# A change to a kernel

A Trainium2 kernel in raw Bass. Each change is traced through the code before it is run; then its result is given, and at the end why.

## The inputs

From the reference program:

~~~python
kernel_name = 'mk_xattn_ffn_d2_seqx_r8_9cd1f1'
~~~

The reference program's inputs, by name, type and shape:

~~~text
x: float32 [4, 512, 128]
ctx_1024: float32 [4, 154, 128]
mask_BxS2_bf1: bool [4, 154]
L0_xattn_Wq: float32 [128, 128]
L0_xattn_bq: float32 [128]
L0_xattn_Wk: float32 [128, 128]
L0_xattn_bk: float32 [128]
L0_xattn_Wv: float32 [128, 128]
L0_xattn_bv: float32 [128]
L0_xattn_Wo: float32 [128, 128]
L0_xattn_bo: float32 [128]
L0_ffn_W1: float32 [8, 128, 512]
L0_ffn_b1: float32 [8, 512]
L0_ffn_W2: float32 [8, 512, 128]
L0_ffn_b2: float32 [8, 128]
L0_ffn_Wr: float32 [128, 8]
L0_ffn_br: float32 [8]
L1_xattn_Wk1: float32 [128, 128]
L1_xattn_Wq1: float32 [128, 128]
L1_xattn_Wv1: float32 [128, 128]
L1_xattn_Wk2: float32 [128, 128]
L1_xattn_Wq2: float32 [128, 128]
L1_xattn_Wv2: float32 [128, 128]
L1_xattn_W1: float32 [128, 128]
L1_xattn_b1: float32 [128]
L1_xattn_W2: float32 [128, 128]
L1_xattn_b2: float32 [128]
L1_xattn_gamma: float32 [128]
L1_xattn_beta: float32 [128]
L1_ffn_gate_weight: float32 [32, 128]
L1_ffn_e_score_correction_bias: float32 [32]
L1_ffn_experts_gate_up: float32 [32, 128, 128]
L1_ffn_experts_down: float32 [32, 128, 64]
L1_ffn_shared_gate_w: float32 [128, 128]
L1_ffn_shared_up_w: float32 [128, 128]
L1_ffn_shared_down_w: float32 [128, 128]
~~~

## The kernel

This version passes the check below. Parts that the changes do not touch are left out, as marked.

~~~python
from contextlib import ExitStack
import numpy as np
import concourse.bass as bass
from concourse import mybir
F32 = mybir.dt.float32
F32R = mybir.dt.float32r
U8 = mybir.dt.uint8
ALU = mybir.AluOpType
ACT = mybir.ActivationFunctionType
AX = mybir.AxisListType
P = 128
NB, S, D = 4, 512, 128
NT = S // P
LK = 154
LT = LK - P
TP = 32
KW = P + TP
NH, HD = 16, 8
NG, HG = 4, 4
E0, H0 = 8, 512
NC0 = E0 * H0 // P
E1, I1 = 32, 64
NP1 = E1 * I1 // P
GRP, GS, TOPG, TOPK = 8, 4, 4, 6
CPAD = P + HG * TP
MASK_FILL = -1.0e8
BIG = 3.0e38
VB = 32
EARLY = [("w_k", P, P), ("w_v", P, P), ("w_q", P, P), ("ident", P, P), ("valid", P, 2), ("wo", P, 2 * P),
         ("wr", P, E0), ("b1T", P, NC0), ("b2dup", 2 * E0, P), ("pick0", 2 * E0, E0)]
LATE = [(n, P, P) for n in ("w_k1", "w_q1", "w_v1", "w_k2", "w_q2", "w_v2", "w_f1", "w_f2", "trimask")]
LATE += [("wgate", P, E1), ("b1f", P, 1), ("pick1", 2 * E1, E1)]
EARLY_ROWS = [("row_bk", 1, P), ("row_bv", 1, P), ("row_bq", 1, P), ("row_bo", 1, P), ("row_br", 1, E0)]
LATE_ROWS = [("row_b2f", 1, P), ("row_gamma", 1, P), ("row_beta", 1, P), ("row_gb", 1, E1)]
def width(pack):
    return sum(columns for _, _, columns in pack)
def f32r_parts(v):
    def rnd(u):
        m, e = np.frexp(np.float64(u))
        return float(np.ldexp(np.round(m * 4096.0) / 4096.0, e))
    hi = rnd(v)
    return hi, rnd(float(v) - hi)
def by_time(*parts):
    heads = [[next(p), k, p] for k, p in enumerate(parts)]
    while heads:
        head = min(heads, key=lambda h: h[:2])
        yield head[0]
        time = next(head[2], None)
        if time is None:
            heads.remove(head)
        else:
            assert time >= head[0]
            head[0] = time
def merged(*stages):
    for _ in by_time(*stages):
        pass
class Signal:
    def __init__(self, sem, per, first=0):
        self.sem, self.per, self.first = sem, per, first
    def at(self, b, k):
        return self.first + b * self.per + k
    def then(self):
        return Signal(self.sem, self.per, self.at(NB, 0))
GROUP = 7
A_FIRST = 16
LEAD = {"load": (-16, -29), "masks": (-8.05, -23), "stats": (-12.6, -24.1), "norm": (-9, -21), "sum": (-1.2, -22.2),
        "k": (-11.5, -18.8), "k32": (-9.5, -17), "kn": (-7.9, -16.6), "xT": (-8, -19), "xT32": (-7.1, -18.4), "q": (-6.4, -17.2),
        "q32": (-4.4, -9.9), "kt0": (-4.5, -11.8), "ks0": (-3.8, -10.9), "kt1": (-4.2, 2.6), "ks1": (0.5, 3.1),
        "kst0": (2, -9), "kst1": (2.5, 5.2), "v": (-4, 2.2), "v32": (-2.1, 4.2), "vt": (4.2, 4.6), "vm": (5, 5.8)}
B_CHUNK = [1.6, 2.1, 2.1, 2.1]
B_START = [A_FIRST + NB * NG * GROUP + GROUP + 4]
for step in B_CHUNK:
    B_START.append(B_START[-1] + NC0 * step)
C_STEP = [1.75, 1.75, 1.75, 1.9]
C_START = [B_START[b + 1] + 8 for b in range(NB)]
D_CHUNK = [2.8, 2.6, 2.4, 2.4]
D_START = [B_START[NB] + 1]
for step in D_CHUNK:
    D_START.append(D_START[-1] + (NP1 + 1) * step)
def group_time(b, g):
    return A_FIRST + GROUP * (NG * b + g)
def lead_time(b, name):
    return group_time(b, 0) + LEAD[name][min(b, 1)]
def score_time(b, g):
    return group_time(b, g) + GROUP
def chunk_time(b, c):
    return B_START[b] + B_CHUNK[b] * c
def self_time(b, t):
    return C_START[b] + C_STEP[b] * t
def unit_time(b, n):
    return D_START[b] + D_CHUNK[b] * n
def prepare0_time(b):
    return chunk_time(b - 1, 14) if b else group_time(3, 0) + 5.1
def prepare1_time(b):
    return unit_time(b - 1, 5) if b else chunk_time(NB - 1, 12)
PREPARE0 = [(6.3, 8.2, 9.9, 12.7, 13.6, 14, 19.7, 22), (2.8, 5.2, 7.5, 9.5, 7, 12, 14, 16.5)]
def build_program(nc, a):
    ctx = ExitStack()
    def sb(name, shape, dt=F32):
        return ctx.enter_context(nc.sbuf_tensor(name, shape, dt))
    def sig(name, per):
        return Signal(ctx.enter_context(nc.semaphore(name)), per)
    small, full = {}, {}
    def packed(name, pack, broadcast=False):
        whole = sb(name, [P, width(pack)])
        at = 0
        for n, partitions, columns in pack:
            small[n] = whole[0:P if broadcast else partitions, at:at + columns]
            full[n] = whole[:, at:at + columns]
            at += columns
        return whole
# ... lines 112 to 115 left out
    ident, trimask, valid = small["ident"], small["trimask"], small["valid"]
# ... lines 117 to 121 left out
    X2 = sb("X2", [P, NB, NT, P])
    ps = ctx.enter_context(nc.psum_tensor("ps", [P, 8, 512], F32))
    bank = [ps[:, i, :] for i in range(8)]
    RING, ACC, MISC = (bank[4], bank[5]), bank[6], bank[7]
    xn2 = sb("xn2", [P, NT, P])
    xT32 = sb("xT32", [P, S])
# ... lines 128 to 132 left out
    HR = h32.shape[1]
    class Norm:
        def __init__(self, name, eps):
            self.eps = eps
            self.st = sb(name + "_st", [P, NT, 6])
            self.mv = sb(name + "_mv", [P, NT, 2])
            self.ve = sb(name + "_ve", [P, NT])
            self.y0 = sb(name + "_y0", [P, NT])
            self.t = sb(name + "_t", [P, 4, NT])
            self.steps = sig(name + "_steps", 2 * NT + 4)
            self.power = sig(name + "_power", 2)
            self.out = sig(name + "_out", NT)
        def vector(self, eng, b, src, dst, time, later=None):
# ... lines 146 to 165 left out
        def gpsimd(self, eng, b, time):
            yield time + 1.2
            eng.wait_ge(self.steps.sem, self.steps.at(b, 2 * NT))
            nc.gpsimd.tensor_scalar(self.ve[:], self.mv[:, :, 1], self.eps, None, ALU.add).then_inc(self.power.sem, 1)
            eng.wait_ge(self.power.sem, self.power.at(b, 1))
            nc.gpsimd.tensor_tensor(self.y0[:], self.ve[:], mhalf[:], ALU.pow).then_inc(self.power.sem, 1)
# ... lines 172 to 189 left out
    WT = sb("WT", [P, 2, S])
    WB = sb("WB", [P, 2, S])
# ... lines 192 to 206 left out
    CT = sb("CT", [E1, 2, S])
    CB = sb("CB", [P, 4, S])
    CR = CB.shape[1]
    wt_dram = nc.dram_tensor("wt_rows", (2, E0, S), F32, kind="Internal").ap()
    ct_dram = nc.dram_tensor("ct_rows", (2, E1, S), F32, kind="Internal").ap()
    own_a = ExitStack()
    def sb_a(name, shape, dt=F32):
        return own_a.enter_context(nc.sbuf_tensor(name, shape, dt))
    x_in = sb_a("x_in", [P, NT, P])
    xn = sb_a("xn", [P, NT, P])
    xT = sb_a("xT", [P, S])
# ... lines 218 to 221 left out
    k32 = sb_a("k32", [P, 2, P])
    km = sb_a("km", [P, 2, P])
    v32 = sb_a("v32", [P, 2, P])
    vtm = sb_a("vtm", [P, P])
    KN = sb_a("KN", [P, 2, NH, TP], F32R)
    KS = sb_a("KS", [P, NG, HG, KW], F32R)
    KST = sb_a("KST", [P, NG, HG * TP], F32R)
    VM = sb_a("VM", [P, NG, HG, VB])
    VT = sb_a("VT", [P, NG, P])
    QN = [sb_a(f"QN{i}", [P, NT, NH, TP], F32R) for i in range(2)]
    QS = sb_a("QS", [P, NG, S], F32R)
    NM = sb_a("NM", [P, NT, NH])
    OZ = sb_a("OZ", [P, S])
    w_out = sb_a("w_out", [P, P])
    rz = sb_a("rz", [P, NT, HG])
    ON = sb_a("ON", [P, NT, NG, HG * HD])
    q32, OT = xn, acc_o
    P32 = [h32[:, i, :] for i in range(HR)] + [ty[:, i, :] for i in range(2)]
    PR = len(P32)
# ... lines 241 to 253 left out
    PT = sb("PT", [P, NT, S])
# ... lines 255 to 287 left out
    a_k_ps, a_k32, a_v_ps, a_v32 = sig("a_k_ps", 1), sig("a_k32", 1), sig("a_v_ps", 1), sig("a_v32", 1)
# ... lines 289 to 294 left out
    MU = NT * 2
    a_m_ps, a_nm, a_nmq = sig("a_m_ps", NG * MU), sig("a_nm", NG * MU), sig("a_nmq", 2 * NG)
    a_q2_ps, a_q2s = sig("a_q2_ps", NG), sig("a_q2s", NG)
    NU = HG + 1
    a_s_ps, a_exp = (sig(n, NG * NU) for n in ("a_s_ps", "a_exp"))
    a_pv, a_oz, a_ozt_ps, a_on = sig("a_pv", NG), sig("a_oz", NG), sig("a_ozt_ps", NG), sig("a_on", 2 * NG)
    a_ot_ps, a_ot = sig("a_ot_ps", 1), sig("a_ot", 1)
    a_y_ps, a_x1 = sig("a_y_ps", 1), sig("a_x1", 1)
# ... lines 303 to 323 left out
    ND = NP1 + 1
    d_xT_ps, d_xT, d_xs, d_lg_ps, d_sig = b_xT_ps.then(), b_xT.then(), b_xs.then(), b_lg_ps.then(), sig("d_sig", 1)
    d_r = sig("d_r", 10 + 4 * NT)
    d_ct_ps, d_ct = sig("d_ct_ps", 1), sig("d_ct", 1)
    d_g_ps, d_u_ps, d_silu, d_t, d_dn = (sig(n, ND) for n in ("d_g_ps", "d_u_ps", "d_silu", "d_t", "d_dn"))
    d_rows, d_cb, d_h = sig("d_rows", 16), [sig(f"d_cb{i}", 32 * NP1 // CR) for i in range(CR)], sig("d_h", NP1)
    d_oT, d_o_ps, d_x4, d_out = sig("d_oT", 1), b_o_ps.then(), sig("d_x4", 1), sig("d_out", 16)
    x_dram = a["x"].rearrange("b (i p) d -> b p i d", p=P)
    out_dram = a["out"].rearrange("b (i p) d -> b p i d", p=P)
    def four(bk):
        return bk.rearrange("p (i d) -> p i d", i=NT)
    def over_tiles(row, n=NT):
        return row.unsqueeze(1).to_broadcast([row.shape[0], n, row.shape[1]])
    NPIECE, NHALF = 4, 8
    pieces1 = [(a["sh"][:, 0:2 * P], 2 * P, shs, 0)]
    pieces1 += [(a["gu"][:, 1024 * k:1024 * k + 1024], 1024, gus, 1024 * k) for k in range(NPIECE)]
    NZERO, NONE, NPAD, NLATE = 7, 2 + 1 + HG + 1, 3, 2
    first_columns = width(EARLY[:[n for n, _, _ in EARLY].index("wo")])
    def w1_time(k):
        return group_time(0, k + 1) + 3.3
    def gu_time(k):
        return max(chunk_time(NB - 1, 8 * k + 4), B_START[NB - 1] + 6) if k else C_START[0] + 10
    block = ctx.enter_context(nc.Block())
    @block.sync
    def _(sp):
        def load_context(b):
            yield lead_time(b, "load") + 0.1
            sp.wait_ge(a_v_ps.sem, a_v_ps.at(b, 0))
            sp.wait_ge(a_mk.sem, a_mk.at(b, 0))
            sp.dma_start(ctxA[:], a["ctxT"][b]).then_inc(a_ctx_in.sem, 16)
            sp.dma_start(mask8[:], a["mask"][b]).then_inc(a_ctx_in.sem, 16)
        def load_x(b):
            yield lead_time(b, "load")
            if b:
                sp.wait_ge(a_xb.sem, a_xb.at(b, 0))
                sp.wait_ge(ln_a.out.sem, ln_a.out.at(b, 0))
            sp.dma_start(x_in[:], x_dram[b]).then_inc(a_x_in.sem, 16)
        def constants():
# ... lines 362 to 366 left out
            for g in range(NG):
                o, c = 64 * (g % 2), first_columns + P * (g // 2)
                sp.dma_start(w_out[TP * g:TP * g + TP, :], a["early"][o:o + TP, c:c + P]).then_inc(wo_loaded.sem, 16)
            sp.dma_start(late[:], a["late"]).then_inc(late_loaded.sem, 16)
            sp.dma_start(late_rows[:], a["late_rows"].partition_broadcast(P)).then_inc(late_loaded.sem, 16)
# ... lines 372 to 375 left out
        def second_weights():
            for k, (src, w, _, _) in enumerate(pieces1):
                yield gu_time(k) - 4
                if k == 0:
                    sp.wait_ge(a_x1.sem, a_x1.at(NB - 1, 1))
                if k >= 2:
                    sp.wait_ge(gu_lo.sem, k - 1)
                sp.dma_start(raw1[:, k % 2, 0:w], src).then_inc(gu_loaded[k % 2].sem, 16)
                if k == 2:
                    sp.wait_ge(b_y.sem, b_y.at(NB - 1, NP1))
                    sp.dma_start(dns, a["dn"]).then_inc(down1_loaded.sem, 16)
        def load_context1(b):
            yield C_START[b] - 4
            if b:
                sp.wait_ge(c_kv2_ps.sem, c_kv2_ps.at(b, 0))
            else:
                sp.wait_ge(a_x1.sem, a_x1.at(NB - 1, 1))
            sp.dma_start(ctxC[:], a["ctxT"][b]).then_inc(c_ctx_in.sem, 16)
# ... lines 394 to 427 left out
        def store(b):
            yield unit_time(b, ND) + 6
            sp.wait_ge(d_x4.sem, d_x4.at(b, 1))
            sp.dma_start(out_dram[b], xo).then_inc(d_out.sem, 16)
# ... lines 432 to 437 left out
        def constants():
            yield 0
            nc.gpsimd.memset(mhalf[:], -0.5).then_inc(zeros.sem, 1)
            nc.gpsimd.memset(KN[:, :, :, 28:TP].bitcast(F32), 0.0).then_inc(zeros.sem, 1)
            nc.gpsimd.memset(QN[0][:, :, :, 28:TP].bitcast(F32), 0.0).then_inc(zeros.sem, 1)
            nc.gpsimd.memset(KS[:].bitcast(F32), 0.0).then_inc(zeros.sem, 1)
            nc.gpsimd.memset(VT[:], 0.0).then_inc(zeros.sem, 1)
            nc.gpsimd.memset(VM[:, :, :, 2 * HD:VB], 0.0).then_inc(zeros.sem, 1)
            nc.gpsimd.memset(QN[1][:, :, :, 28:TP].bitcast(F32), 0.0).then_inc(zeros.sem, 1)
            pool.wait_ge(zeros.sem, 1)
        def split1():
            for k, (_, w, dst, c) in enumerate(pieces1):
                yield gu_time(k) + 1
                pool.wait_ge(gu_hi.sem, k + 1)
                nc.gpsimd.tensor_tensor(dst[:, 1, c:c + w], raw1[:, k % 2, 0:w], dst[:, 0, c:c + w].bitcast(F32),
                                        ALU.subtract).then_inc(gu_lo.sem, 1)
        def stage_a(b):
            yield from ln_a.gpsimd(pool, b, lead_time(b, "stats"))
            def tails(h):
                pool.wait_ge(a_ks.sem, a_ks.at(b, 4 * (h + 1)))
                if b:
                    pool.wait_ge(a_s_ps.sem, a_s_ps.at(b - 1, NU * 2 * (h + 1)))
                g = slice(2 * h, 2 * h + 2)
                nc.gpsimd.tensor_copy(KST[:, g].rearrange("p g (j k) -> p g j k", j=HG), KS[:, g, :, P:KW].bitcast(F32)).then_inc(a_kst.sem, 1)
            def values():
                yield lead_time(b, "vm")
                if b:
                    pool.wait_ge(a_pv.sem, a_pv.at(b, 0))
                pool.wait_ge(a_v32.sem, a_v32.at(b, 1))
                vh = v32[:, 0, :].rearrange("p (g j d) -> p g j d", j=HG, d=HD)
                nc.gpsimd.tensor_copy(VM[:, :, :, 0:HD], vh).then_inc(a_vmain.sem, 1)
            def key_tails():
                yield lead_time(b, "kst0")
                tails(0)
                yield lead_time(b, "kst1")
                tails(1)
            yield from by_time(values(), key_tails())
        def stage_b(b):
            for e in range(E0):
                yield chunk_time(b, 4 * e + 6.2) + 1.2
                pool.wait_ge(b_ty.sem, b_ty.at(b, e + 1))
                if e:
                    pool.wait_ge(b_acc.sem, b_acc.at(b, e))
                else:
                    pool.wait_ge(b_base.sem, b_base.at(b, 1))
                nc.gpsimd.tensor_tensor(acc_o[:], acc_o[:], ty[:, e % 2, :], ALU.add).then_inc(b_acc.sem, 1)
        def stage_c(b):
            def at(t):
                return self_time(b, t)
            yield from ln_c.gpsimd(pool, b, at(0))
            yield from ln_n1.gpsimd(pool, b, at(15.5))
            yield from ln_n2.gpsimd(pool, b, at(23.9))
            yield at(26.8)
            pool.wait_ge(c_n2.sem, c_n2.at(b, 2))
            if b:
                pool.wait_ge(c_a3.sem, c_a3.at(b, 0))
            nc.gpsimd.tensor_tensor(norm2b[:], norm2[:], over_tiles(rows["b2f"]), ALU.add).then_inc(c_n2b.sem, 1)
            yield from ln_n3.gpsimd(pool, b, at(31.6))
# ... lines 496 to 500 left out
    def _(act):
        def copy(dst, src):
            return nc.scalar.activation(dst, src, ACT.Copy)
        def warm_up():
            yield 0
            nc.scalar.dma_start(ctxA[:], a["ctxT"][0]).then_inc(a_ctx_in.sem, 16)
            nc.scalar.dma_start(early_rows[:], a["early_rows"].partition_broadcast(P)).then_inc(early_loaded.sem, 16)
            nc.scalar.dma_start(mask8[:], a["mask"][0]).then_inc(a_ctx_in.sem, 16)
            act.wait_ge(zeros.sem, 1)
            nc.scalar.activation(warm[:], mhalf[:], ACT.Exp)
        def split0():
            for k in range(NHALF):
                yield w1_time(k)
                c = slice(512 * k, 512 * k + 512)
                act.wait_ge(w1_loaded.sem, 16)
                copy(w1s[:, 0, c], w1raw[:, c]).then_inc(w1_hi.sem, 1)
        def split1():
            for k, (_, w, dst, c) in enumerate(pieces1):
                yield gu_time(k)
                act.wait_ge(gu_loaded[k % 2].sem, 16 * (k // 2 + 1))
                if k:
                    act.wait_ge(b_h_ps.sem, b_h_ps.at(NB - 1, 8 * k))
                copy(dst[:, 0, c:c + w], raw1[:, k % 2, 0:w]).then_inc(gu_hi.sem, 1)
        def prepare_a(b):
            yield lead_time(b, "xT32")
            act.wait_ge(a_xT_ps.sem, a_xT_ps.at(b, 1))
            copy(xT[:], bank[7]).then_inc(a_xT.sem, 1)
        def query_stacks(b):
            for g in range(NG):
                yield group_time(b, g) - 0.8
                act.wait_ge(a_qt_ps.sem, a_qt_ps.at(b, g + 1))
                if b:
                    act.wait_ge(a_s_ps.sem, a_s_ps.at(b - 1, NU * (g + 1)))
                copy(QS[:, g, :], bank[6 + g % 2]).then_inc(a_qs.sem, 1)
        def key_stacks(b):
            for h in range(2):
                yield lead_time(b, f"ks{h}")
                act.wait_ge(a_kt_ps.sem, a_kt_ps.at(b, h + 1))
                if b:
                    act.wait_ge(a_s_ps.sem, a_s_ps.at(b - 1, NU * 2 * (h + 1)))
                    act.wait_ge(a_kst.sem, a_kst.at(b - 1, h + 1))
                else:
                    act.wait_ge(zeros.sem, 4)
                src = bank[6 + h][:, 0:2 * KW].rearrange("p (g k) -> p g k", g=2)
                for j in range(HG):
                    q = slice(TP * j, TP * j + TP)
                    copy(KS[q, 2 * h:2 * h + 2, j, :], src[q]).then_inc(a_ks.sem, 1)
        def group(b, g):
            yield group_time(b, g) + 5.3
            act.wait_ge(a_q2_ps.sem, a_q2_ps.at(b, g + 1))
            copy(QS[:, g, :], bank[5]).then_inc(a_q2s.sem, 1)
            for u in range(NU):
                yield score_time(b, g) + 0.4 + 0.5 * u
                n = g * NU + u
                act.wait_ge(a_s_ps.sem, a_s_ps.at(b, n + 1))
                turn = b * NG * NU + n
                if turn >= PR:
                    act.wait_ge(a_pv.sem, (turn - PR) // NU + 1)
                nc.scalar.activation(P32[turn % PR], bank[2 + n % 2], ACT.Exp,
                                     scale=float(1 / np.sqrt(HD))).then_inc(a_exp.sem, 1)
            yield score_time(b, g) + 4.9
            act.wait_ge(a_pv.sem, a_pv.at(b, g + 1))
            copy(OZ[:], bank[4]).then_inc(a_oz.sem, 1)
        def output(b):
            yield score_time(b, NG - 1) + 7.7
            act.wait_ge(a_ot_ps.sem, a_ot_ps.at(b, 1))
            copy(OT[:], bank[5]).then_inc(a_ot.sem, 1)
        def prepare_b(b):
            T = prepare0_time(b)
            yield T + PREPARE0[b > 0][1] + 0.6
            act.wait_ge(b_xT_ps.sem, b_xT_ps.at(b, 1))
            if b:
                act.wait_ge(b_xs.sem, b_xs.at(b, 0))
            copy(xT32[:], bank[3 if b else 7]).then_inc(b_xT.sem, 1)
            yield T + PREPARE0[b > 0][5]
            act.wait_ge(b_sd.sem, b_sd.at(b, 1))
            nc.scalar.activation(ex[:], dl[:], ACT.Exp).then_inc(b_ex.sem, 1)
            yield T + PREPARE0[b > 0][7] + 0.6
            act.wait_ge(b_wt_ps.sem, b_wt_ps.at(b, 1))
            if b == 0:
                act.wait_ge(pads.sem, 1)
            elif b >= 2:
                act.wait_ge(b_rows.sem, b_rows.at(b - 1, 0))
            copy(WT[0:E0, b % 2, :], bank[3 if b else 7][0:E0, :]).then_inc(b_wt.sem, 1)
        def stage_b(b):
            def base():
                yield chunk_time(b, 4.1) + 0.7
                act.wait_ge(b_base_ps.sem, b_base_ps.at(b, 1))
                if b:
                    act.wait_ge(b_o_ps.sem, b_o_ps.at(b, 0))
                copy(acc_o[:], bank[3]).then_inc(b_base.sem, 1)
            def gelus():
                for c in range(NC0):
                    yield chunk_time(b, c) + 0.8
                    act.wait_ge(b_h_ps.sem, b_h_ps.at(b, c + 1))
                    if b == 0 and c == 0:
                        act.wait_ge(early_loaded.sem, 48)
                    if b * NC0 + c >= HR:
                        act.wait_ge(b_y.sem, b_y.at(b, c - HR + 1))
                    elif c == 0:
                        act.wait_ge(a_pv.sem, a_pv.at(NB - 1, NG))
                    nc.scalar.activation(h32[:, c % HR, :], bank[c % 2], ACT.Gelu, bias=b1T[:, c:c + 1]).then_inc(b_gelu.sem, 1)
            yield from by_time(gelus(), base())
        def stage_c(b):
            def at(t):
                return self_time(b, t)
            if b == 0:
                yield at(-2.2)
                act.wait_ge(c_fold.sem, 1)
                copy(QT1[:], RING[0]).then_inc(c_fold.sem, 1)
                yield at(-0.8)
                act.wait_ge(c_fold.sem, 3)
                copy(wqk[:].rearrange("p w d -> p (w d)"), RING[1][:, 0:2 * P]).then_inc(c_fold.sem, 1)
            yield at(0.6)
            act.wait_ge(c_kv2_ps.sem, c_kv2_ps.at(b, 1))
            copy(K2T[:], RING[0][:, 0:LK]).then_inc(c_kv2.sem, 1)
            copy(V2m[:], RING[1][:, 0:P]).then_inc(c_kv2.sem, 1)
            if b == 0:
                act.wait_ge(late_set.sem, NLATE)
# ... lines 620 to 631 left out
            def move_pt(i):
                act.wait_ge(c_pt_ps.sem, c_pt_ps.at(b, i + 1))
                copy(PT[:, 0:i + 1, i * P:(i + 1) * P], four(MISC)[:, 0:i + 1, :]).then_inc(c_pt.sem, 1)
# ... lines 635 to 663 left out
        def prepare_d(b):
            T = prepare1_time(b)
# ... lines 666 to 700 left out
    def _(dve):
        V = nc.vector
        c_hi, c_lo = f32r_parts(-MASK_FILL * np.sqrt(HD))
        def constants():
# ... lines 705 to 707 left out
            V.memset(mks[:, :, E1:], BIG).then_inc(pads.sem, 1)
            V.memset(QN[0][:, :, :, 26:28].bitcast(F32), 1.0).then_inc(ones.sem, 1)
            yield lead_time(0, "stats") + 1
            dve.wait_ge(early_loaded.sem, 32)
# ... lines 712 to 715 left out
            for j in range(HG):
                q, c = slice(TP * j, TP * j + TP), VB * j + HD
                V.tensor_copy(VT[q, :, c:c + HD], valid[q, 1:2].unsqueeze(2).to_broadcast([TP, NG, HD])).then_inc(ones.sem, 1)
            V.memset(QN[1][:, :, :, 26:28].bitcast(F32), 1.0).then_inc(ones.sem, 1)
            yield C_START[0] - 2
            dve.wait_ge(late_loaded.sem, 32)
            dve.wait_ge(a_x1.sem, a_x1.at(NB - 1, 1))
            V.memset(V2t[:], 0.0).then_inc(late_set.sem, 1)
            V.memset(P2Tt[:], 0.0).then_inc(late_set.sem, 1)
        def prepare_a(b):
            def masks():
                yield lead_time(b, "masks")
                dve.wait_ge(a_ctx_in.sem, a_ctx_in.at(b, 32))
                V.tensor_copy(mk[:], mask8[:]).then_inc(a_mk.sem, 1)
                dve.wait_ge(a_mk.sem, a_mk.at(b, 1))
                V.tensor_tensor(mkd[:], mk[:], valid, ALU.subtract).then_inc(a_mk.sem, 1)
            def normalised():
                yield lead_time(b, "stats")
                dve.wait_ge(a_x_in.sem, a_x_in.at(b, 16))
                if b:
                    dve.wait_ge(a_qn.sem, a_qn.at(b, 0))
                yield from ln_a.vector(dve, b, x_in, xn, lead_time(b, "stats"), lead_time(b, "norm"))
            def keys():
                yield lead_time(b, "k32")
                dve.wait_ge(a_k_ps.sem, a_k_ps.at(b, 1))
                kps = bank[6][:, 0:2 * P].rearrange("p (t d) -> p t d", t=2)
                V.tensor_tensor(k32[:], kps, over_tiles(rows["bk"], 2), ALU.add).then_inc(a_k32.sem, 1)
                yield lead_time(b, "kn")
                dve.wait_ge(a_k32.sem, a_k32.at(b, 1))
                dve.wait_ge(a_mk.sem, a_mk.at(b, 2))
                V.tensor_tensor(km[:], k32[:], mk[:].unsqueeze(2).to_broadcast([P, 2, P]), ALU.mult).then_inc(a_km.sem, 1)
                if b:
                    dve.wait_ge(a_kt_ps.sem, a_kt_ps.at(b, 0))
# ... lines 749 to 751 left out
                kh = km[:].rearrange("p t (h d) -> p t h d", d=HD)
                dve.wait_ge(a_km.sem, a_km.at(b, 1))
                twice = kh.rearrange("p t h d -> p (t h) d").unsqueeze(2).to_broadcast([P, 2 * NH, 2, HD])
                V.tensor_copy(KN[:, :, :, 0:2 * HD].rearrange("p t h (s d) -> p (t h) s d", s=2), twice).then_inc(a_kn.sem, 1)
                dve.wait_ge(a_kn.sem, a_kn.at(b, 3))
                V.tensor_tensor(KN[:, :, :, 2 * HD:3 * HD], kh, KN[:, :, :, 0:HD].bitcast(F32), ALU.subtract).then_inc(a_kn.sem, 1)
            def values():
                yield lead_time(b, "v32")
                dve.wait_ge(a_v_ps.sem, a_v_ps.at(b, 1))
                vps = bank[5][:, 0:2 * P].rearrange("p (t d) -> p t d", t=2)
                if b:
                    dve.wait_ge(a_vmain.sem, a_vmain.at(b, 0))
                V.tensor_tensor(v32[:], vps, over_tiles(rows["bv"], 2), ALU.add).then_inc(a_v32.sem, 1)
                yield lead_time(b, "vt")
                dve.wait_ge(a_v32.sem, a_v32.at(b, 1))
                V.tensor_scalar(vtm[:], v32[:, 1, :], valid[:, 1:2], None, ALU.mult).then_inc(a_vtm.sem, 1)
                if b:
                    dve.wait_ge(a_pv.sem, a_pv.at(b, 0))
                else:
                    dve.wait_ge(ones.sem, NONE)
                dve.wait_ge(a_vtm.sem, a_vtm.at(b, 1))
                vt = vtm[:].rearrange("p (g j d) -> p g j d", j=HG, d=HD)
                for j in range(HG):
                    q, o = slice(TP * j, TP * j + TP), VB * j
                    V.tensor_copy(VT[q, :, o:o + HD], vt[q, :, j, :]).then_inc(a_vtail.sem, 1)
            def queries():
                yield lead_time(b, "q32")
                dve.wait_ge(a_q_ps.sem, a_q_ps.at(b, 1))
                V.tensor_tensor(q32[:], four(bank[7]), over_tiles(rows["bq"]), ALU.add).then_inc(a_q32.sem, 1)
                qn = QN[b % 2]
                if b >= 2:
                    dve.wait_ge(a_q2_ps.sem, a_q2_ps.at(b - 1, 0))
                elif b == 1:
                    dve.wait_ge(ones.sem, NONE)
                dve.wait_ge(a_q32.sem, a_q32.at(b, 1))
                qh = q32[:].rearrange("p i (h d) -> p i h d", d=HD)
                twice = qh.rearrange("p i h d -> p (i h) d").unsqueeze(2).to_broadcast([P, NT * NH, 2, HD])
                V.tensor_copy(qn[:, :, :, 0:4 * HD].rearrange("p i h (s d) -> p (i h) s d", d=HD)[:, :, 0:3:2, :], twice).then_inc(a_qn.sem, 1)
                V.memset(qn[:, :, :, 24:26].bitcast(F32), 0.0).then_inc(a_qn.sem, 1)
                dve.wait_ge(a_qn.sem, a_qn.at(b, 1))
                V.tensor_tensor(qn[:, :, :, HD:2 * HD], qh, qn[:, :, :, 0:HD].bitcast(F32), ALU.subtract).then_inc(a_qn.sem, 1)
            def biased():
                yield lead_time(b, "sum")
                dve.wait_ge(a_x_in.sem, a_x_in.at(b, 16))
                V.tensor_tensor(X2[:, b, :, :], x_in[:], over_tiles(rows["bo"]), ALU.add).then_inc(a_xb.sem, 1)
            yield from by_time(normalised(), masks(), keys(), values(), queries(), biased())
        def split0():
            for k in range(NHALF):
                yield w1_time(k) + 1.2
                c = slice(512 * k, 512 * k + 512)
                dve.wait_ge(w1_hi.sem, k + 1)
                V.tensor_tensor(w1s[:, 1, c], w1raw[:, c], w1s[:, 0, c].bitcast(F32), ALU.subtract).then_inc(w1_lo.sem, 1)
        def maxima(b, g):
            G = group_time(b, g)
            qn = QN[b % 2]
            for u in range(MU):
                yield G + 0.42 * u + 0.35
                i, half = divmod(u, 2)
                dve.wait_ge(a_m_ps.sem, a_m_ps.at(b, g * MU + u + 1))
                src = bank[u % 2][:, 0:2 * KW].rearrange("p (h k) -> p h k", h=2)[:, :, 0:LK]
                h = HG * g + 2 * half
                V.tensor_reduce(NM[:, i, h:h + 2], src, AX.X, ALU.max, negate=True).then_inc(a_nm.sem, 1)
            yield G + 3.75
            dve.wait_ge(a_nm.sem, a_nm.at(b, (g + 1) * MU))
            dve.wait_ge(a_qt_ps.sem, a_qt_ps.at(b, g + 1))
            nm = NM[:, :, HG * g:HG * g + HG].unsqueeze(3)
            V.tensor_copy(qn[:, :, HG * g:HG * g + HG, 24:25], nm).then_inc(a_nmq.sem, 1)
            dve.wait_ge(a_nmq.sem, a_nmq.at(b, 2 * g + 1))
            V.tensor_tensor(qn[:, :, HG * g:HG * g + HG, 25:26], nm,
                            qn[:, :, HG * g:HG * g + HG, 24:25].bitcast(F32), ALU.subtract).then_inc(a_nmq.sem, 1)
        def normalise(b, g):
            yield score_time(b, g) + 6.4
            src = four(bank[4])
            dve.wait_ge(a_ozt_ps.sem, a_ozt_ps.at(b, g + 1))
            V.reciprocal(rz[:], src[:, :, HD::VB]).then_inc(a_on.sem, 1)
            dve.wait_ge(a_on.sem, a_on.at(b, 2 * g + 1))
            if b:
                dve.wait_ge(a_ot_ps.sem, a_ot_ps.at(b, 0))
            V.tensor_tensor(ON[:, :, g, :].rearrange("p i (h d) -> p i h d", d=HD),
                            src.rearrange("p i (h d) -> p i h d", d=VB)[:, :, :, 0:HD],
                            rz[:].unsqueeze(3).to_broadcast([P, NT, HG, HD]), ALU.mult).then_inc(a_on.sem, 1)
        def output(b):
            yield score_time(b, NG - 1) + 10.6
            dve.wait_ge(a_xb.sem, a_xb.at(b, 1))
            dve.wait_ge(a_y_ps.sem, a_y_ps.at(b, 1))
            V.tensor_tensor(X2[:, b, :, :], four(bank[5]), X2[:, b, :, :], ALU.add).then_inc(a_x1.sem, 1)
        def split_xT(b, s, ready, done):
            dve.wait_ge(ready.sem, ready.at(b, 1))
            V.tensor_copy(xThi[:, s % 2, :], xT32[:]).then_inc(done.sem, 1)
            dve.wait_ge(done.sem, done.at(b, 1))
            V.tensor_tensor(xTlo[:, s % 2, :], xT32[:], xThi[:, s % 2, :].bitcast(F32), ALU.subtract).then_inc(done.sem, 1)
        def prepare_b(b):
            T = prepare0_time(b)
            yield T - 0.1
            dve.wait_ge(a_x1.sem, a_x1.at(b, 1))
            if b:
                dve.wait_ge(b_xT_ps.sem, b_xT_ps.at(b, 0))
            yield from ln_b.vector(dve, b, X2[:, b, :, :], xn2, T, T + PREPARE0[b > 0][0])
            def halves():
                yield T + PREPARE0[b > 0][4]
                if b >= 2:
                    dve.wait_ge(b_h_ps.sem, b_h_ps.at(b - 1, 0))
                split_xT(b, b, b_xT, b_xs)
            yield from by_time(halves(), routing(b, T))
        def routing(b, T):
            yield T + PREPARE0[b > 0][3]
            dve.wait_ge(b_lg_ps.sem, b_lg_ps.at(b, 1))
            V.tensor_tensor(lg[:], bank[3 if b else 7][:, 0:NT * E0].rearrange("p (i e) -> p i e", i=NT),
                            over_tiles(row_br), ALU.add).then_inc(b_lg.sem, 1)
            dve.wait_ge(b_lg.sem, b_lg.at(b, 1))
            for i in range(NT):
# ... lines 863 to 876 left out
        def stage_b(b):
            x1 = X2[:, b, :, :]
            for e in range(E0):
                yield chunk_time(b, 4 * e + 6.2) + 0.5
                dve.wait_ge(b_y.sem, b_y.at(b, 4 * e + 4))
                dve.wait_ge(b_wb[e % 2].sem, b_wb[e % 2].at(b, 16 * (e // 2 + 1)))
                if b * E0 + e >= 2:
                    dve.wait_ge(b_acc.sem, b_acc.at(b, e - 1))
                V.tensor_tensor(ty[:, e % 2, :], bank[2], WB[:, e % 2, :], ALU.mult).then_inc(b_ty.sem, 1)
            yield chunk_time(b, NC0) + 7
            dve.wait_ge(b_o_ps.sem, b_o_ps.at(b, 1))
            V.tensor_tensor(x1, four(bank[3]), x1, ALU.add).then_inc(b_x2.sem, 1)
        def affine(src, dst, b, done):
            V.tensor_tensor(gn[:], src, over_tiles(rows["gamma"]), ALU.mult).then_inc(done.sem, 1)
            dve.wait_ge(done.sem, done.at(b, 1))
            V.tensor_tensor(dst[:], gn[:], over_tiles(rows["beta"]), ALU.add).then_inc(done.sem, 1)
        def stage_c(b):
            def at(t):
                return self_time(b, t)
# ... lines 896 to 900 left out
            def scale_rows(i):
                w = (i + 1) * P
                dve.wait_ge(c_p.sem, c_p.at(b, i + 1))
                V.reciprocal(r1[:, i:i + 1], z1[:, i:i + 1]).then_inc(c_r.sem, 1)
                dve.wait_ge(c_r.sem, c_r.at(b, i + 1))
                if b or i >= 2:
                    dve.wait_ge(c_pt_ps.sem, c_pt_ps.at(b, max(0, i - 1)))
                V.tensor_scalar(PN1[:, i % 2, 0:w], P1[:, i % 2, 0:w], r1[:, i:i + 1], None, ALU.mult).then_inc(c_pn.sem, 1)
# ... lines 909 to 973 left out
        def prepare_d(b):
            T = prepare1_time(b)
# ... lines 976 to 990 left out
            def step(*writes):
                nonlocal k
                for ins in writes:
                    k += 1
                    ins.then_inc(d_r.sem, 1)
                dve.wait_ge(d_r.sem, d_r.at(b, k))
# ... lines 997 to 1019 left out
        def stage_d(b):
# ... lines 1021 to 1041 left out
            else:
                dve.wait_ge(b_acc.sem, b_acc.at(NB, 0))
            V.tensor_tensor(xo, four(bank[3]), x3, ALU.add).then_inc(d_x4.sem, 1)
        every = range(NB)
        merged(constants(), *map(prepare_a, every), split0(), *(maxima(b, g) for b in every for g in range(NG)),
# ... lines 1047 to 1049 left out
    def _(pe):
        M = nc.tensor.matmul
        last_read = [None] * 8
        def claim(k):
            if last_read[k]:
                pe.wait_ge(*last_read[k])
        def read_by(k, signal, value):
            last_read[k] = signal.sem, value
        def transpose4(dst, src):
            for i in range(NT):
                last = nc.tensor.transpose(dst[:, i * P:(i + 1) * P], src[:, i, :], ident)
            return last
        def product3(dst, w, x, start, stop):
            M(dst, w[0], xThi[:, x, :], start=start, stop=False)
            M(dst, w[1], xThi[:, x, :], start=False, stop=False)
            return M(dst, w[0], xTlo[:, x, :], start=False, stop=stop)
        def query_stack(dst, qn, g):
            for i in range(NT):
                src = qn[:, i, HG * g:HG * g + HG, :].rearrange("p h c -> p (h c)").bitcast(F32)
                last = nc.tensor.transpose(dst[:, i * P:(i + 1) * P], src, ident)
            return last
        def context_product(dst, n):
            for t in range(2):
                last = M(dst[:, t * P:(t + 1) * P], ctxA[:, t * P:(t + 1) * P], w_in[n], start=True, stop=True)
            return last
        def context_keys(b):
            yield lead_time(b, "k")
            pe.wait_ge(a_ctx_in.sem, a_ctx_in.at(b, 32))
            claim(6)
            context_product(bank[6], "k").then_inc(a_k_ps.sem, 1)
            read_by(6, a_k32, a_k32.at(b, 1))
        def context_values(b):
            yield lead_time(b, "v")
            claim(5)
            context_product(bank[5], "v").then_inc(a_v_ps.sem, 1)
            read_by(5, a_v32, a_v32.at(b, 1))
        def queries(b):
            yield lead_time(b, "xT")
            pe.wait_ge(ln_a.out.sem, ln_a.out.at(b, NT))
            claim(7)
            transpose4(bank[7], xn).then_inc(a_xT_ps.sem, 1)
            read_by(7, a_xT, a_xT.at(b, 1))
            yield lead_time(b, "q")
            claim(7)
            for i in range(NT):
                last = M(four(bank[7])[:, i, :], xT[:, i * P:(i + 1) * P], w_in["q"], start=True, stop=True)
            last.then_inc(a_q_ps.sem, 1)
            read_by(7, a_q32, a_q32.at(b, 1))
            for g in range(NG):
                yield group_time(b, g) - 1.4
                k = 6 + g % 2
                pe.wait_ge(a_qn.sem, a_qn.at(b, 3))
                claim(k)
                query_stack(bank[k], QN[b % 2], g).then_inc(a_qt_ps.sem, 1)
                read_by(k, a_qs, a_qs.at(b, g + 1))
        def keys(b):
# ... lines 1106 to 1117 left out
                    last = nc.tensor.transpose(dst[:, gg, P:KW], src[0:TP, 1, :], ident[0:TP, 0:TP])
                last.then_inc(a_kt_ps.sem, 1)
                read_by(6 + h, a_ks, a_ks.at(b, HG * (h + 1)))
        def maxima(b, g):
            for u in range(MU):
                yield group_time(b, g) + 0.42 * u
                if u == 0:
                    pe.wait_ge(a_qs.sem, a_qs.at(b, g + 1))
                    pe.wait_ge(a_ks.sem, a_ks.at(b, HG * (g // 2 + 1)))
                claim(u % 2)
                i, half = divmod(u, 2)
                M(bank[u % 2][:, 0:2 * KW], QS[:, g, i * P:(i + 1) * P],
                  KS[:, g, 2 * half:2 * half + 2, :].rearrange("p h k -> p (h k)"), start=True, stop=True).then_inc(a_m_ps.sem, 1)
                read_by(u % 2, a_nm, a_nm.at(b, g * MU + u + 1))
        def scores(b, g):
            G = group_time(b, g)
            yield G + 4.6
            pe.wait_ge(a_nmq.sem, a_nmq.at(b, 2 * g + 2))
            claim(5)
            query_stack(bank[5], QN[b % 2], g).then_inc(a_q2_ps.sem, 1)
            read_by(5, a_q2s, a_q2s.at(b, g + 1))
            for u in range(NU):
                yield score_time(b, g) + 0.5 * u
                n = g * NU + u
                k = 2 + n % 2
                if u == 0:
                    pe.wait_ge(a_q2s.sem, a_q2s.at(b, g + 1))
                if u == HG:
                    pe.wait_ge(a_kst.sem, a_kst.at(b, g // 2 + 1))
                claim(k)
                lhs = KS[:, g, u, 0:P] if u < HG else KST[:, g, :]
                M(bank[k], lhs, QS[:, g, :], start=True, stop=True).then_inc(a_s_ps.sem, 1)
                read_by(k, a_exp, a_exp.at(b, n + 1))
        def values(b, g):
            yield score_time(b, g) + 3
            if g == 0:
                pe.wait_ge(a_vmain.sem, a_vmain.at(b, 1))
                pe.wait_ge(a_vtail.sem, a_vtail.at(b, HG))
            turn = (b * NG + g) * NU
            claim(4)
            pe.wait_ge(a_exp.sem, turn + HG)
            for j in range(HG):
                M(bank[4][VB * j:VB * j + VB, :], VM[:, g, j, :], P32[(turn + j) % PR], start=True, stop=False)
            pe.wait_ge(a_exp.sem, turn + NU)
            M(bank[4], VT[:, g, :], P32[(turn + HG) % PR], start=False, stop=True).then_inc(a_pv.sem, 1)
            read_by(4, a_oz, a_oz.at(b, g + 1))
            yield score_time(b, g) + 5.7
            claim(4)
            transpose4(bank[4], OZ[:].rearrange("p (i t) -> p i t", i=NT)).then_inc(a_ozt_ps.sem, 1)
            read_by(4, a_on, a_on.at(b, 2 * (g + 1)))
        def output(b):
            yield score_time(b, NG - 1) + 7.2
            pe.wait_ge(a_on.sem, a_on.at(b, 2 * NG))
            claim(5)
            for i in range(NT):
                src = ON[:, i, :, :].rearrange("p g c -> p (g c)")
                last = nc.tensor.transpose(bank[5][:, i * P:(i + 1) * P], src, ident)
            last.then_inc(a_ot_ps.sem, 1)
            read_by(5, a_ot, a_ot.at(b, 1))
            yield score_time(b, NG - 1) + 8.2
            pe.wait_ge(a_ot.sem, a_ot.at(b, 1))
            if b == 0:
                pe.wait_ge(wo_loaded.sem, 16 * NG)
            claim(5)
            for i in range(NT):
                last = M(four(bank[5])[:, i, :], OT[:, i * P:(i + 1) * P], w_out[:], start=True, stop=True)
            last.then_inc(a_y_ps.sem, 1)
            read_by(5, a_x1, a_x1.at(b, 1))
        def prepare_b(b):
            T = prepare0_time(b)
            k = 3 if b else 7
            yield T + PREPARE0[b > 0][1]
            pe.wait_ge(ln_b.out.sem, ln_b.out.at(b, NT))
            claim(k)
            transpose4(bank[k], xn2).then_inc(b_xT_ps.sem, 1)
            read_by(k, b_xT, b_xT.at(b, 1))
            yield T + PREPARE0[b > 0][2]
            claim(k)
            if b == 0:
                pe.wait_ge(early_loaded.sem, 48)
            for i in range(NT):
                last = M(bank[k][:, i * E0:(i + 1) * E0], xT32[:, i * P:(i + 1) * P], w_r, start=True, stop=True)
            last.then_inc(b_lg_ps.sem, 1)
            read_by(k, b_lg, b_lg.at(b, 1))
            yield T + PREPARE0[b > 0][7]
            pe.wait_ge(b_w.sem, b_w.at(b, 4))
            claim(k)
            for i in range(NT):
                last = nc.tensor.transpose(bank[k][0:E0, i * P:(i + 1) * P], wn[:, i, :], ident)
            last.then_inc(b_wt_ps.sem, 1)
            read_by(k, b_wt, b_wt.at(b, 1))
        def parts(w, c):
            return w[:, 0, c * P:(c + 1) * P], w[:, 1, c * P:(c + 1) * P]
        def stage_b(b):
            def first():
                for c in range(NC0):
                    yield chunk_time(b, c)
                    if c == 0:
                        pe.wait_ge(b_xs.sem, b_xs.at(b, 2))
                        if b == 0:
                            pe.wait_ge(w1_lo.sem, NHALF)
                    claim(c % 2)
                    product3(bank[c % 2], parts(w1s, c), b % 2, True, True).then_inc(b_h_ps.sem, 1)
                    read_by(c % 2, b_gelu, b_gelu.at(b, c + 1))
            def weights():
                yield chunk_time(b, 4.1)
                pe.wait_ge(b_wt.sem, b_wt.at(b, 1))
                claim(3)
                M(bank[3], b2dup, WT[:, b % 2, :], start=True, stop=True).then_inc(b_base_ps.sem, 1)
                read_by(3, b_base, b_base.at(b, 1))
            def second():
# ... lines 1229 to 1245 left out
            def at(t):
                return self_time(b, t)
# ... lines 1248 to 1286 left out
            def turn(i):
                pe.wait_ge(c_pn.sem, c_pn.at(b, i + 1))
                if b or i:
                    pe.wait_ge(c_pt.sem, c_pt.at(b, i))
                for kc in range(i + 1):
                    last = nc.tensor.transpose(MISC[:, kc * P:(kc + 1) * P], PN1[:, i % 2, kc * P:(kc + 1) * P], ident)
                last.then_inc(c_pt_ps.sem, 1)
            def attend(i):
                pe.wait_ge(c_pt.sem, c_pt.at(b, i + 1))
                for kc in range(i + 1):
                    last = M(four(ACC)[:, i, :], PT[:, kc, i * P:(i + 1) * P], V1[:, kc, :], start=(kc == 0), stop=(kc == i))
                return last
# ... lines 1299 to 1354 left out
        def prepare_d(b):
            T = prepare1_time(b)
# ... lines 1357 to 1375 left out
            def gate_up(n, k):
                return parts(shs, k) if n == 0 else parts(gus, 2 * (n - 1) + k)
# ... lines 1378 to 1417 left out
def kernel(**inputs):
# ... lines 1419 to 1437 left out
    arrays = {
# ... lines 1439 to 1444 left out
        "pick0": np.tile(np.eye(E0, dtype=np.float32), (2, 1)),
        "pick1": np.tile(np.eye(E1, dtype=np.float32), (2, 1)),
# ... lines 1447 to 1452 left out
        "b2dup": np.tile(i["L0_ffn_b2"], (2, 1)),
# ... lines 1454 to 1462 left out
    def pack(parts):
        out = np.zeros((max(n for _, n, _ in parts), width(parts)), np.float32)
        at = 0
        for name, partitions, columns in parts:
            out[0:partitions, at:at + columns] = arrays.pop(name).reshape(partitions, columns)
            at += columns
        return out
# ... lines 1470 to 1473 left out
    aps = {n: nc.dram_tensor(n + "_dram", v.shape, mybir.dt.from_np(v.dtype), kind="ExternalInput").ap()
           for n, v in arrays.items()}
    aps["out"] = nc.dram_tensor("out_dram", (NB, S, D), F32, kind="ExternalOutput").ap()
# ... lines 1477 to 1480 left out
~~~

## The check

Each version is built for the chip and then run in the instruction-level simulator with its race detector on. The run must end, and the outputs must be finite and agree with the reference within bounds. A version can fail by a data race, a semaphore race, a deadlock, NaN or inf, wrong values, a read of memory that it has not written, or a refusal by the build. The simulator fills memory that was never written with NaN and refuses most reads of bytes that still belong to an earlier tile.

## Change 1, to the kernel above

~~~diff
--- before.py
+++ after.py
@@ -64,9 +64,9 @@
 GROUP = 7
 A_FIRST = 16
 LEAD = {"load": (-16, -29), "masks": (-8.05, -23), "stats": (-12.6, -24.1), "norm": (-9, -21), "sum": (-1.2, -22.2),
-        "k": (-11.5, -18.8), "k32": (-9.5, -17), "kn": (-7.9, -16.6), "xT": (-8, -19), "xT32": (-7.1, -18.4), "q": (-6.4, -17.2),
-        "q32": (-4.4, -9.9), "kt0": (-4.5, -11.8), "ks0": (-3.8, -10.9), "kt1": (-4.2, 2.6), "ks1": (0.5, 3.1),
-        "kst0": (2, -9), "kst1": (2.5, 5.2), "v": (-4, 2.2), "v32": (-2.1, 4.2), "vt": (4.2, 4.6), "vm": (5, 5.8)}
+        "k": (-11.5, -17), "k32": (-9.5, -16.2), "kn": (-7.9, -15.9), "xT": (-8, -19), "xT32": (-7.1, -18.4), "q": (-6.4, -17.2),
+        "q32": (-4.4, -16.5), "qn": (-4.4, -9.9), "kt0": (-4.5, -11.8), "ks0": (-3.8, -10.9), "kt1": (-4.2, 2.6), "ks1": (0.5, 3.1),
+        "kst0": (2, -9), "kst1": (2.5, 5.2), "v": (-4, 2.2), "v32": (-2.1, 3.9), "vt": (4.2, 4.6), "vm": (5, 5.8)}
 B_CHUNK = [1.6, 2.1, 2.1, 2.1]
 B_START = [A_FIRST + NB * NG * GROUP + GROUP + 4]
 for step in B_CHUNK:
@@ -330,6 +330,9 @@
     d_oT, d_o_ps, d_x4, d_out = sig("d_oT", 1), b_o_ps.then(), sig("d_x4", 1), sig("d_out", 16)
     x_dram = a["x"].rearrange("b (i p) d -> b p i d", p=P)
     out_dram = a["out"].rearrange("b (i p) d -> b p i d", p=P)
+    maxima_banks = (0, 1, 5)
+    def maxima_bank(b, g, u):
+        return bank[maxima_banks[(b * NG * MU + g * MU + u) % len(maxima_banks)]]
     def four(bk):
         return bk.rearrange("p (i d) -> p i d", i=NT)
     def over_tiles(row, n=NT):
@@ -548,7 +551,7 @@
         def group(b, g):
             yield group_time(b, g) + 5.3
             act.wait_ge(a_q2_ps.sem, a_q2_ps.at(b, g + 1))
-            copy(QS[:, g, :], bank[5]).then_inc(a_q2s.sem, 1)
+            copy(QS[:, g, :], bank[6 + g % 2]).then_inc(a_q2s.sem, 1)
             for u in range(NU):
                 yield score_time(b, g) + 0.4 + 0.5 * u
                 n = g * NU + u
@@ -564,7 +567,7 @@
         def output(b):
             yield score_time(b, NG - 1) + 7.7
             act.wait_ge(a_ot_ps.sem, a_ot_ps.at(b, 1))
-            copy(OT[:], bank[5]).then_inc(a_ot.sem, 1)
+            copy(OT[:], bank[6]).then_inc(a_ot.sem, 1)
         def prepare_b(b):
             T = prepare0_time(b)
             yield T + PREPARE0[b > 0][1] + 0.6
@@ -758,7 +761,7 @@
             def values():
                 yield lead_time(b, "v32")
                 dve.wait_ge(a_v_ps.sem, a_v_ps.at(b, 1))
-                vps = bank[5][:, 0:2 * P].rearrange("p (t d) -> p t d", t=2)
+                vps = bank[6][:, 0:2 * P].rearrange("p (t d) -> p t d", t=2)
                 if b:
                     dve.wait_ge(a_vmain.sem, a_vmain.at(b, 0))
                 V.tensor_tensor(v32[:], vps, over_tiles(rows["bv"], 2), ALU.add).then_inc(a_v32.sem, 1)
@@ -778,6 +781,7 @@
                 yield lead_time(b, "q32")
                 dve.wait_ge(a_q_ps.sem, a_q_ps.at(b, 1))
                 V.tensor_tensor(q32[:], four(bank[7]), over_tiles(rows["bq"]), ALU.add).then_inc(a_q32.sem, 1)
+                yield lead_time(b, "qn")
                 qn = QN[b % 2]
                 if b >= 2:
                     dve.wait_ge(a_q2_ps.sem, a_q2_ps.at(b - 1, 0))
@@ -808,7 +812,7 @@
                 yield G + 0.42 * u + 0.35
                 i, half = divmod(u, 2)
                 dve.wait_ge(a_m_ps.sem, a_m_ps.at(b, g * MU + u + 1))
-                src = bank[u % 2][:, 0:2 * KW].rearrange("p (h k) -> p h k", h=2)[:, :, 0:LK]
+                src = maxima_bank(b, g, u)[:, 0:2 * KW].rearrange("p (h k) -> p h k", h=2)[:, :, 0:LK]
                 h = HG * g + 2 * half
                 V.tensor_reduce(NM[:, i, h:h + 2], src, AX.X, ALU.max, negate=True).then_inc(a_nm.sem, 1)
             yield G + 3.75
@@ -834,7 +838,7 @@
             yield score_time(b, NG - 1) + 10.6
             dve.wait_ge(a_xb.sem, a_xb.at(b, 1))
             dve.wait_ge(a_y_ps.sem, a_y_ps.at(b, 1))
-            V.tensor_tensor(X2[:, b, :, :], four(bank[5]), X2[:, b, :, :], ALU.add).then_inc(a_x1.sem, 1)
+            V.tensor_tensor(X2[:, b, :, :], four(bank[6]), X2[:, b, :, :], ALU.add).then_inc(a_x1.sem, 1)
         def split_xT(b, s, ready, done):
             dve.wait_ge(ready.sem, ready.at(b, 1))
             V.tensor_copy(xThi[:, s % 2, :], xT32[:]).then_inc(done.sem, 1)
@@ -1080,9 +1084,9 @@
             read_by(6, a_k32, a_k32.at(b, 1))
         def context_values(b):
             yield lead_time(b, "v")
-            claim(5)
-            context_product(bank[5], "v").then_inc(a_v_ps.sem, 1)
-            read_by(5, a_v32, a_v32.at(b, 1))
+            claim(6)
+            context_product(bank[6], "v").then_inc(a_v_ps.sem, 1)
+            read_by(6, a_v32, a_v32.at(b, 1))
         def queries(b):
             yield lead_time(b, "xT")
             pe.wait_ge(ln_a.out.sem, ln_a.out.at(b, NT))
@@ -1124,18 +1128,20 @@
                 if u == 0:
                     pe.wait_ge(a_qs.sem, a_qs.at(b, g + 1))
                     pe.wait_ge(a_ks.sem, a_ks.at(b, HG * (g // 2 + 1)))
-                claim(u % 2)
+                k = maxima_banks[(b * NG * MU + g * MU + u) % len(maxima_banks)]
+                claim(k)
                 i, half = divmod(u, 2)
-                M(bank[u % 2][:, 0:2 * KW], QS[:, g, i * P:(i + 1) * P],
+                M(bank[k][:, 0:2 * KW], QS[:, g, i * P:(i + 1) * P],
                   KS[:, g, 2 * half:2 * half + 2, :].rearrange("p h k -> p (h k)"), start=True, stop=True).then_inc(a_m_ps.sem, 1)
-                read_by(u % 2, a_nm, a_nm.at(b, g * MU + u + 1))
+                read_by(k, a_nm, a_nm.at(b, g * MU + u + 1))
         def scores(b, g):
             G = group_time(b, g)
             yield G + 4.6
             pe.wait_ge(a_nmq.sem, a_nmq.at(b, 2 * g + 2))
-            claim(5)
-            query_stack(bank[5], QN[b % 2], g).then_inc(a_q2_ps.sem, 1)
-            read_by(5, a_q2s, a_q2s.at(b, g + 1))
+            k = 6 + g % 2
+            claim(k)
+            query_stack(bank[k], QN[b % 2], g).then_inc(a_q2_ps.sem, 1)
+            read_by(k, a_q2s, a_q2s.at(b, g + 1))
             for u in range(NU):
                 yield score_time(b, g) + 0.5 * u
                 n = g * NU + u
@@ -1168,21 +1174,21 @@
         def output(b):
             yield score_time(b, NG - 1) + 7.2
             pe.wait_ge(a_on.sem, a_on.at(b, 2 * NG))
-            claim(5)
+            claim(6)
             for i in range(NT):
                 src = ON[:, i, :, :].rearrange("p g c -> p (g c)")
-                last = nc.tensor.transpose(bank[5][:, i * P:(i + 1) * P], src, ident)
+                last = nc.tensor.transpose(bank[6][:, i * P:(i + 1) * P], src, ident)
             last.then_inc(a_ot_ps.sem, 1)
-            read_by(5, a_ot, a_ot.at(b, 1))
+            read_by(6, a_ot, a_ot.at(b, 1))
             yield score_time(b, NG - 1) + 8.2
             pe.wait_ge(a_ot.sem, a_ot.at(b, 1))
             if b == 0:
                 pe.wait_ge(wo_loaded.sem, 16 * NG)
-            claim(5)
-            for i in range(NT):
-                last = M(four(bank[5])[:, i, :], OT[:, i * P:(i + 1) * P], w_out[:], start=True, stop=True)
+            claim(6)
+            for i in range(NT):
+                last = M(four(bank[6])[:, i, :], OT[:, i * P:(i + 1) * P], w_out[:], start=True, stop=True)
             last.then_inc(a_y_ps.sem, 1)
-            read_by(5, a_x1, a_x1.at(b, 1))
+            read_by(6, a_x1, a_x1.at(b, 1))
         def prepare_b(b):
             T = prepare0_time(b)
             k = 3 if b else 7
~~~

### Trace

**Step 1. The diff in order.**
- `LEAD`: for b≥1, "k" moves to -17, "k32" to -16.2, "kn" to -15.9, "q32" to -16.5, "v32" to 3.9. A new "qn" is (-4.4, -9.9).
- `maxima_banks` and `maxima_bank`: banks 0, 1, 5 rotate by the global unit index.
- ACT `group` reads the second query stack from bank `6 + g % 2`; ACT `output` reads bank 6.
- DVE `values` reads bank 6. DVE `queries` has a new yield "qn" after q32. DVE `maxima` reads the rotating bank. DVE `output` reads bank 6.
- PE `context_values`, `maxima`, `scores` and `output` write the same banks, with `claim` and `read_by` changed to match.
- No buffer grows and no semaphore is added.

**Step 2. Do writer and reader name the same bank?** PE uses `maxima_banks[(b * NG * MU + g * MU + u) % len(maxima_banks)]` with NG*MU = 32, and DVE calls `maxima_bank(b, g, u)` with the same expression.
- First trip (0,0,0): index 0, bank 0. (0,0,2): bank 5.
- Middle (1,2,3): 32+16+3 = 51, 51%3 = 0, bank 0.
- Last (3,3,7): 127%3 = 1, bank 1.

The slice is 2*KW = 320 fp32 columns of 512, one bank, with `start=True`. V, q2, ot and y each have writer and reader on bank 6, or on 6+g%2 for q2. These agree.

**Step 3. Do the time generators stay monotone?** `by_time` asserts `time >= head[0]`. DVE queries: -4.4, -4.4 for b=0 and -16.5, -9.9 later. DVE keys: -16.2, -15.9. DVE values: 3.9, 4.6. PE queries: -19, -17.2, then G-1.4. None goes backward, so the assertion holds.

**Step 4. The three maxima banks.** Unit n claims the reader of unit n-3: `read_by(k, a_nm, a_nm.at(b, g * MU + u + 1))`. For (0,0,3), bank 0 waits for a_nm ≥ 1. DVE issues that reduce at G+0.35, before PE's u=3 at G+1.26. Across groups, (0,1,0) is index 8, bank 5, and waits for unit 5. No cycle arises. Bank 5 has no other printed user in this phase. Stage c uses it as RING[1], partly left out; by then PE has passed `a_nmq` of the last group, which DVE issues after waiting for all a_nm, so those reads are complete.

**Step 5. Bank 6 in batch 0.** Relative to G0: k -11.5, kt0 -4.5, v -4, query stack 0 at -1.4, q2 at 4.6.
- v now claims bank 6 behind `a_ks.at(0, 4)`, which ACT issues at -3.8. Could that ACT copy need PE work after v? It waits for a_kt_ps from kt0 (-4.5) and for zeros ≥ 4; no.
- PE's kt1 at -4.2 stands before v and uses bank 7, whose reader is q32 on DVE at -4.4, fed by q at -6.4.
- Query stack 0 waits for a_v32 at DVE -2.1, which needs v at -4.

This chain closes. Part of `keys` is left out; its printed `read_by(6 + h, a_ks, ...)` supplies the claim.

**Step 6. Bank 6 in a middle batch, b=2, times from its G0.** Batch 1's G0 is at -28.
- output(0): ot at -20.8, ACT copy -20.3, y at -19.8, x1 on DVE at -17.4.
- k at -17 claims a_x1 of batch 0; DVE k32 at -16.2.
- Query stack (1,2) at -15.4 claims a_k32; ACT copies at -14.8.
- kt0 at -11.8 claims that a_qs; ks0 on ACT at -10.9.
- q2 of (1,2) at -9.4 claims a_ks; ACT at -8.7.
- Query stack (2,0) at -1.4; ACT at -0.8.
- v at 2.2 claims a_qs; DVE v32 at 3.9.
- q2 of (2,0) at 4.6 claims a_v32; ACT at 5.3.
- output(1): ot at 7.2 claims a_q2s; y at 8.2; x1 at 10.6; the next k at 11.

Every claim waits for a read placed earlier than the claiming write. ks0 also waits for `a_s_ps.at(b - 1, NU * 2)`, the last score of (1,1) on PE at -12, ahead of kt0. In the last batch no later k exists, and output(3) claims q2s of (3,2). For b=1 no output(-1) exists, and k claims q2s of (0,0), ACT 5.3-28 = -22.7. No cycle.

**Step 7. Bank 7, newly shared with q2 of odd g.** Query stack (1,1) at -22.4, ACT -21.8; xT at -19, ACT -18.4; q at -17.2, DVE q32 -16.5; q2 of (1,1) at -16.4 claims a_q32. With q32 still at -9.9, would DVE have held PE? It would have been later than other DVE work needing PE, but it has moved to -16.5. DVE before it: reduces of (1,1) end at -17.71, x1 at -17.4, nmq at -17.25. All need PE work at -18.06 or earlier. PE's q needs ACT -18.4, behind the exp at -18.6, whose score is at -19. Closed.

In batch 3, prepare_b(0) joins: T = G0+5.1. q2 of (3,1) at 11.6, ACT 12.3; xT at 13.3, ACT 13.9; logits at 15, DVE 17.8; query stack (3,3) at 19.6; q2 at 25.6, ACT 26.3; wt at 27.1, ACT 27.7. Each reader precedes the next claim.

**Step 8. Does q32 = xn survive from -16.5 to -9.9?** q32 waits for a_q_ps, which follows a_xT and hence the transposes that read xn. The next writer of xn is ln_a of b+1, after `dve.wait_ge(a_qn.sem, a_qn.at(b, 0))`, placed at +3.9. The qn reads still wait for a_q32, and QN reuse still waits for a_q2_ps. The x_in reload waits are unchanged.

**Step 9. k and kn later.** k waits for a_ctx_in, long issued. ctxA is not reloaded until `a_v_ps`, after v. kn at -15.9 still waits for a_km and a_mk, and kt0 is at -11.8. v32 at 3.9 follows the nmq at 3.75, and vt at 4.6 waits for a_v32. The Pool VM copy at 5.8 waits for a_v32 too.

**Step 10. Bank rules and later phases.** The Trainium skill's PSUM page says two engines may not touch one bank × quadrant at once and that the guard should be by bank; every moved write has `claim` by bank. Stage b's banks 0 and 1 claim the last a_nm readers. ACC is bank 6, last read by x1 of batch 3; stage c's context load waits for `a_x1.at(NB - 1, 1)`, though its first ACC write is left out.

**Step 11. Forecast.** No fault was found. The riskiest new access is v, written into bank 6 amid query stacks and key stacks; `claim(6)` with `read_by(6, a_v32, a_v32.at(b, 1))` closes it, and the DVE order at 3.9 avoids a cycle. The remaining doubt is in the left-out lines. The version is expected to pass.

Verdict before the run: it passes the check (chance of passing: 90 in 100).

### Result

The version passed the check.

## Why change 1 passed

A near version deadlocked:

~~~text
DeadlockException: Deadlock detected!
simulate(): machine quiescent with 21 timeline(s) still parked — deadlock:
  Core 0: PE waits for DVE, DVE waits for PE.
  Core 0: PE is stuck at I-4793 (Matmult, kernel.py:1075): a_x1 (Sem174) is 0 and must be >= 1. DVE I-2266 (TensorTensor, kernel.py:839) would add 1, but comes 3 instructions after I-2261, where DVE is stuck; 3 more instructions would add to it.
  Core 0: DVE is stuck at I-2261 (TensorReduce, kernel.py:815): a_m_ps (Sem160) is 46 and must be >= 47. PE I-4796 (Matmult, kernel.py:1131) would add 1, but comes 2 instructions after I-4793,
~~~

From that version to this one (the hunks that bear on the fault; 5 others are left out):

~~~diff
--- before.py
+++ after.py
@@ -65,5 +65,5 @@
 A_FIRST = 16
 LEAD = {"load": (-16, -29), "masks": (-8.05, -23), "stats": (-12.6, -24.1), "norm": (-9, -21), "sum": (-1.2, -22.2),
-        "k": (-11.5, -18.8), "k32": (-9.5, -17), "kn": (-7.9, -16.6), "xT": (-8, -19), "xT32": (-7.1, -18.4), "q": (-6.4, -17.2),
+        "k": (-11.5, -17), "k32": (-9.5, -16.2), "kn": (-7.9, -15.9), "xT": (-8, -19), "xT32": (-7.1, -18.4), "q": (-6.4, -17.2),
         "q32": (-4.4, -16.5), "qn": (-4.4, -9.9), "kt0": (-4.5, -11.8), "ks0": (-3.8, -10.9), "kt1": (-4.2, 2.6), "ks1": (0.5, 3.1),
         "kst0": (2, -9), "kst1": (2.5, 5.2), "v": (-4, 2.2), "v32": (-2.1, 3.9), "vt": (4.2, 4.6), "vm": (5, 5.8)}
~~~

The tight place is bank 6 between one batch's output and the context keys two batches on. The output product now ends with `read_by(6, a_x1, a_x1.at(b, 1))`, so `claim(6)` before the "k" product waits for DVE's add. With batch 2's first group as zero, that add of batch 0 stands at -17.4 on DVE, behind the last (1,1) reduce at -17.71. "k" at -17 puts the PE wait after the last (1,1) maxima matmul at -18.06, so PE has issued all that DVE needs first.

The near version had "k" at -18.8. PE then met the claim before unit 6 of (1,1) at -18.48. DVE stood at that unit's reduce (-18.13), ahead of the add. The message agrees: PE wants `a_x1` ≥ 1, which is `a_x1.at(0, 1)`; DVE wants `a_m_ps` ≥ 47, which is 32 + 8 + 6 + 1, and each increment lies behind the other's stuck instruction. In the kernel before, "k" at -18.8 was safe because the output used bank 5.

The rule comes from the code and the message: each engine's stream stops at a wait, so the increments needed must not stand behind it in a cycle.

The trace in hindsight. The forecast was right. Step 6 decided it: "k at -17 claims a_x1 of batch 0", with x1 at -17.4, names the wait at which the near version deadlocked; step 7 adds the DVE work ahead of x1 and the PE work it needs, at -18.06 or earlier. Step 11 named v in bank 6 as the riskiest access, though the place of k on PE after the last (1,1) maxima matmul (-17 against -18.06) is what the near run shows to matter. The pass settles, for the simulator, the doubts over left-out `keys`, on which step 5 leaned, and over the first write to ACC in stage c, left open in step 10. It settles nothing about the chip (not run).

To carry over. When a PSUM bank is shared by more products in a hand-ordered schedule, place each claiming write on PE after every matmul that the bank's reader engine must pass before its read; recheck that order for each moved time across neighbouring batches.
